# A change to a kernel

A Trainium2 kernel in raw Bass. Each change is traced through the code before it is run; then its result is given, and at the end why.

## The inputs

The reference program's inputs, by name, type and shape:

~~~text
x: float32 [32, 256, 128]
adj: float32 [32, 256, 256]
L0_gnn_W: float32 [128, 128]
L0_gnn_a: float32 [256, 1]
L1_gnn_w_se: float32 [3, 128]
L1_gnn_b_se: float32 [3]
L1_gnn_conv1_w: float32 [128, 128, 1]
L1_gnn_bn1_g: float32 [128]
L1_gnn_bn1_b: float32 [128]
L1_gnn_bn1_m: float32 [128]
L1_gnn_bn1_v: float32 [128]
L1_gnn_conv2_w: float32 [128, 128, 17]
L1_gnn_bn2_g: float32 [128]
L1_gnn_bn2_b: float32 [128]
L1_gnn_bn2_m: float32 [128]
L1_gnn_bn2_v: float32 [128]
L1_gnn_w_msg: float32 [128, 128]
L1_gnn_b_msg: float32 [128]
L1_gnn_w_ih: float32 [384, 256]
L1_gnn_b_ih: float32 [384]
L1_gnn_w_hh: float32 [384, 128]
L1_gnn_b_hh: float32 [384]
~~~

## The kernel

This version passes the check below. Parts that the changes do not touch are left out, as marked.

~~~python
import numpy as np
import concourse.bass as bass
from concourse import mybir
from contextlib import ExitStack
F32 = mybir.dt.float32
F32R = mybir.dt.float32r
BF16 = mybir.dt.bfloat16
I32 = mybir.dt.int32
ALU = mybir.AluOpType
ACT = mybir.ActivationFunctionType
AX = mybir.AxisListType
B, N, D = 32, 256, 128
PAIRS = B // 2
TAPS = 17
PAD = TAPS // 2
HALF = N // 2 + PAD
GATES = 3
S3 = 3
EPS = 1e-5
NEG = -9000000000000000.0
ALPHA = 0.2
RSQRT_SEED = 1597463007.0
FIRST_STEP, LAST_STEP = -2, PAIRS
LOOP_FROM, LOOP_TO = 2, PAIRS - 2
def kernel_body(nc, x, adj, W, a, w_se, b_se, conv1_w, bn1_g, bn1_b, bn1_m, bn1_v, conv2_w,
# ... lines 26 to 29 left out
    ROWS = [(w_se, 3), (bn1_g, 1), (bn1_b, 1), (bn1_m, 1), (bn1_v, 1), (bn2_g, 1), (bn2_b, 1),
            (bn2_m, 1), (bn2_v, 1), (b_ih, 3), (b_hh, 3)]
    C_SE, C_BN1, C_BN2, C_IH, C_HH = 0, 3, 7, 11, 14
    with ExitStack() as ctx:
        def sb(name, shape, dt=F32):
            return ctx.enter_context(nc.sbuf_tensor(name, shape, dt))
        def sem(name):
            return ctx.enter_context(nc.semaphore(name))
# ... lines 38 to 44 left out
        WT = sb("WT", [128, 128])
# ... lines 46 to 66 left out
        bnt = sb("bnt", [128, 2])
        bnscale = sb("bnscale", [128, 2])
        bnbias = sb("bnbias", [128, 2])
        gate_b = sb("gate_b", [128, 4])
# ... lines 71 to 127 left out
        diffL = sb("diffL", [128, 2, 2, HALF], F32R)
        xcu = sb("xcu", [128, 2 * N])
        ms = sb("ms", [128, 4, 132])
        msg = sb("msg", [128, 4, D])
# ... lines 132 to 140 left out
        affm = sb("affm", [128, 2, 2, N])
        nmpH = sb("nmpH", [128, 2 * N], F32R)
        nmpL = sb("nmpL", [128, 2 * N], F32R)
        xcp = sb("xcp", [128, 2 * N])
        hTb = sb("hTb", [128, 2 * N])
        xcH = sb("xcH", [128, 2 * N], F32R)
        xcL = sb("xcL", [128, 2 * N], F32R)
        tr = sb("tr", [128, 2 * N])
        tz = sb("tz", [128, 2 * N])
# ... lines 150 to 157 left out
        S = [ctx.enter_context(nc.psum_tensor(f"short{i}", [128, 512], F32)) for i in range(3)]
        P_conv2 = ctx.enter_context(nc.psum_tensor("P_conv2", [128, 512], F32))
        P_gate = [ctx.enter_context(nc.psum_tensor(f"P_gate{i}", [128, 512], F32)) for i in range(4)]
        P_r, P_z, P_ni, P_nh = P_gate
        P_hT = S[0]
        P_adjT = [S[1], S[2]]
        P_maskT = P_conv2[:, :].bitcast(BF16)
        P_c1 = P_nh
        P_ms = [P_ni, S[0]]
# ... lines 167 to 169 left out
        P_dist = [S[0], S[1]]
        P_odd = P_ni
        P_outT = S[2]
        P_nmp = S[0]
        rows_zero = sem("rows_zero")
        att_loaded = sem("att_loaded")
# ... lines 176 to 222 left out
        diffL_ready = sem("diffL_ready")
        odd_full = sem("odd_full")
        xcu_ready = sem("xcu_ready")
        ms_full = sem("ms_full")
        ms_ready = sem("ms_ready")
# ... lines 228 to 236 left out
        nmp_full = sem("nmp_full")
        nmpH_ready = sem("nmpH_ready")
        nmpL_ready = sem("nmpL_ready")
        conv2_full = sem("conv2_full")
        hTb_ready = sem("hTb_ready")
        xcp_ready = sem("xcp_ready")
        xcH_ready = sem("xcH_ready")
        xcL_ready = sem("xcL_ready")
        nh_full = sem("nh_full")
        nh_ready = sem("nh_ready")
# ... lines 247 to 265 left out
            def __init__(self, semaphore, per):
                self.sem, self.per = semaphore, per
            def start(self, pair):
                self.base, self.count = pair * self.per, 0
            def mark(self, ins):
                ins.then_inc(self.sem, 1)
                self.count += 1
                return self.base + self.count
            def end(self):
                assert self.count == self.per, (self.count, self.per)
        def steps(eng, body, prepare=None, loop_from=LOOP_FROM, loop_to=LOOP_TO):
            for s in range(FIRST_STEP, loop_from):
                body(s, s % 2, s // 2, s)
                if prepare and s == FIRST_STEP:
                    prepare()
            with eng.Fori(loop_from // 2, loop_to // 2) as i:
                for u in range(2):
                    body(2 * i + u, u, i, None)
            for s in range(loop_to, LAST_STEP + 1):
                body(s, s % 2, s // 2, s)
        def stages(at):
            if at is None:
                return True, True, True, True
            return (0 <= at + 2 < PAIRS, 0 <= at + 1 < PAIRS, 0 <= at < PAIRS, 0 <= at - 1 < PAIRS)
        def conv2_tap(k):
            return conv2_raw[:, :].rearrange("o (i k) -> o k i", k=TAPS)[:, k, :]
        CONV2_W = [conv2_tap(k) for k in range(TAPS)] + [conv2_sum[:, a, :] for a in range(TAPS // 2)]
        GROUPS = [(CONV2_W[k0:k0 + 4], w2H, w2L, k0) for k0 in range(0, len(CONV2_W), 4)]
# ... lines 294 to 296 left out
        PREP_BANKS = P_gate
        LAST_GROUPS = range(len(GROUPS) - len(PREP_BANKS), len(GROUPS))
        FIRST_GROUPS = range(0, LAST_GROUPS[0])
        SUM_GROUP = TAPS // 4
        PREP_STEP = -1
# ... lines 302 to 324 left out
            def step(s, u, half, at):
                if stages(at)[3]:
                    sp.wait_ge(x2_ready, s)
                    sp.dma_start(out_v[s - 1], x2[:, (u + 1) % 2]).then_inc(out_stored[(u + 1) % 2], 16)
                if at is None or 2 <= at + 3 < PAIRS:
                    sp.wait_ge(x1_ready, s + 2)
                    sp.dma_start(adj_sb[:, (u + 3) % 2], adj_v[s + 3]).then_inc(adj_loaded[(u + 3) % 2], 16)
                    sp.dma_start(x_sb[:, (u + 3) % 2], x_v[s + 3]).then_inc(x_loaded[(u + 3) % 2], 16)
# ... lines 333 to 336 left out
        def _(pool):
# ... lines 338 to 353 left out
            def step(s, u, half, at):
                front, mid, back, final = stages(at)
                p, q = s + 2, s + 1
                if final:
                    pool.wait_ge(ng_ready, s)
                    pool.tensor_tensor(hmn[:, :], hT[:, (u + 1) % 2, :], ng[:, :], ALU.subtract).then_inc(hmn_ready, 1)
                if back:
                    pool.wait_ge(c1_ready, s + 1)
                    pool.tensor_tensor(diff[:, :, 0, :], c1[:, :, 0, :], c1[:, :, 1, :], ALU.subtract)
                    pool.tensor_tensor(diff[:, :, 1, 0:HALF - 1], c1[:, :, 0, 1:HALF], c1[:, :, 1, 0:HALF - 1],
                                       ALU.subtract).then_inc(diff_ready, 1)
                    pool.wait_ge(feat_split, s + 1)
                    parts = feat[:, :, 0:12].rearrange("p t (a k) -> p t a k", a=2)[:, :, :, 0:S3]
# ... lines 367 to 369 left out
                    last.then_inc(feat_right, 1)
                if front:
                    chain0.start(p)
                    pool.wait_ge(seed0_ready, p + 1)
                    yy = seed0
                    for it in range(3):
# ... lines 376 to 383 left out
                        yy = rstd0
                    v = chain0.mark(pool.tensor_tensor(nr0[:, :], zeros[:, :], rstd0[:, :], ALU.subtract))
                    pool.wait_ge(chain0.sem, v)
                    pool.tensor_tensor(nmr0[:, :], nr0[:, :], mv0[:, :, 0], ALU.mult).then_inc(rstd0_ready, 1)
# ... lines 388 to 391 left out
                    pool.tensor_tensor(sprod[:, :, :], h0[:, :, :], wa[:, :, :], ALU.mult).then_inc(sprod_ready, 1)
                if front:
                    chainn.start(p)
                    pool.wait_ge(pexp_ready, p + 1)
                    v = chainn.mark(pool.tensor_tensor(pdiff[:, :], pexp[:, 0, :], pexp[:, 1, :], ALU.subtract))
                    chainn.end()
                    if mid:
# ... lines 399 to 407 left out
        def _(pe):
# ... lines 409 to 415 left out
            def prepare():
                pe.wait_ge(mid_loaded, 16 * (len(ROWS) + 4))
                pe.transpose(P_conv2[:, 0:128], conv1_raw[:, :], ident[:, :])
                pe.transpose(P_conv2[:, 128:256], msg_raw[:, :], ident[:, :])
                pe.transpose(P_conv2[:, 256:288], rows[:, :], ident[0:32, 0:32]).then_inc(prep_full, 1)
                prepare_back(FIRST_GROUPS)
            def prepare_back(groups):
                pe.wait_ge(back_loaded, 16 * 3)
                for g in groups:
                    if g == SUM_GROUP:
                        pe.wait_ge(sum_ready, 1)
                    if g >= len(PREP_BANKS):
                        pe.wait_ge(prep_dve, DVE0 + g - len(PREP_BANKS) + 1)
                    bank = PREP_BANKS[g % len(PREP_BANKS)]
                    for k, src in enumerate(GROUPS[g][0]):
                        last = pe.transpose(bank[:, 128 * k:128 * (k + 1)], src, ident[:, :])
                    last.then_inc(prep_full, 1)
            P_even = P_conv2[:, 0:N].rearrange("p (b n) -> p b n", b=2)
            P_next = P_conv2[:, N:2 * N].rearrange("p (b n) -> p b n", b=2)
            P_common = P_odd[:, 0:N].rearrange("p (b n) -> p b n", b=2)
            odd_src = (oddH[:, :, :], oddL[:, :, :])
            diff_src = [(diffH[:, :, c, :], diffL[:, :, c, :]) for c in range(2)]
            PARTS = [(TAPS + a if a < TAPS // 2 else TAPS - 1, odd_src, a, P_common) for a in range(TAPS // 2 + 1)]
            COMMON = len(PARTS)
            PARTS += [(2 * a, diff_src[0], a, P_even) for a in range(TAPS // 2 + 1)]
            PARTS += [(2 * a + 1, diff_src[1], a, P_next) for a in range(TAPS // 2)]
            def conv2(n0, n1):
                for n in range(n0, n1):
                    k, (high, low), a, result = PARTS[n]
                    first = n == 0 or PARTS[n - 1][3] is not result
                    end = n + 1 == len(PARTS) or PARTS[n + 1][3] is not result
                    for w, m in ((w2H, high), (w2H, low), (w2L, high)):
                        last = pe.matmul(result, w[:, k, :], m[:, :, a:a + N // 2], start=first and w is w2H and m is high,
                                         stop=end and w is w2L)
                    if n + 1 == COMMON:
                        last.then_inc(odd_full, 1)
                return last
            def passes(bank, wH, wL, mH, mL, start, stop):
                pe.matmul(bank, wH, mH, start=start, stop=False)
                pe.matmul(bank, wL, mH, start=False, stop=False)
                return pe.matmul(bank, wH, mL, start=False, stop=stop)
            def hidden(g, u):
                passes(P_gate[g][:, :], hhH[:, g, :], hhL[:, g, :], hTH[:, u, :], hTL[:, u, :], True, False)
            def gate(bank, g, source, mH, mL, start=False, stop=False):
                return passes(bank[:, :], ihH[:, 2 * g + source, :], ihL[:, 2 * g + source, :], mH, mL, start, stop)
            def step(s, u, half, at):
                front, mid, back, final = stages(at)
                q, uq = s + 1, (u + 1) % 2
                if back:
                    pe.wait_ge(h1_ready, s + 1)
                    if final:
                        pe.wait_ge(nmpL_ready, s)
                    for j in range(4):
                        last = pe.transpose(P_hT[:, 128 * j:128 * (j + 1)], h1[:, j, :], ident[:, :])
                    last.then_inc(hT_full, 1)
                if mid:
# ... lines 472 to 486 left out
                    if final:
                        pe.wait_ge(xcp_ready, s)
                    elif at == PREP_STEP:
                        pe.wait_ge(prep_dve, 2)
# ... lines 491 to 496 left out
                    last.then_inc(maskT_full, 1)
                if back:
                    if at == PREP_STEP + 1:
                        pe.wait_ge(prep_dve, DVE0 + len(GROUPS))
# ... lines 501 to 506 left out
                    pe.matmul(P_c1[:, :], w1H[:, :], hTL[:, u, :], start=False, stop=True).then_inc(c1_full, 1)
                    for i in range(2):
                        if i == 1:
                            pe.wait_ge(hT_whole, s + 1)
                        for j in range(2):
                            tok = slice(128 * (2 * i + j), 128 * (2 * i + j + 1))
                            last = passes(P_ms[i][:, 132 * j:132 * (j + 1)], hTH[:, u, tok], hTL[:, u, tok],
                                          w_msH[:, :], w_msL[:, :], True, True)
                        last.then_inc(ms_full, 1)
                    hidden(0, u)
                if mid:
                    pe.wait_ge(maskT_ready, q + 1)
                    pe.wait_ge(h0_ready, q + 1)
                    if at == PREP_STEP:
                        pe.wait_ge(prep_dve, DVE0 + len(FIRST_GROUPS))
                    for b in range(2):
                        n = 0
                        for hj in range(2):
                            for part in (h0H, h0L):
                                last = pe.matmul(P_zT[:, 256 * b:256 * (b + 1)], part[:, 2 * b + hj, :],
                                                 maskT[:, b, hj, :], start=(n == 0), stop=(n == 3))
                                n += 1
                    last.then_inc(zT_full, 1)
                if back:
                    pe.wait_ge(c1_ready, s + 1)
                    passes(P_nh[:, :], hhH[:, 2, :], hhL[:, 2, :], hTH[:, u, :], hTL[:, u, :],
                           True, True).then_inc(nh_full, 1)
                    pe.wait_ge(oddL_ready, s + 1)
                    pe.wait_ge(ms_ready, 2 * s + 1)
                    conv2(0, 2)
                    pe.wait_ge(feat_ready, s + 1)
                    for j in range(4):
                        last = pe.transpose(P_feat[:, 128 * j:128 * (j + 1)], feat[:, j, :], ident[:, :])
                    last.then_inc(feat_full, 1)
                    conv2(2, 3)
                if mid:
                    pe.wait_ge(zT_ready, q + 1)
                    pe.wait_ge(adjT_ready, 2 * q + 2)
                    for j in range(4):
                        last = pe.matmul(P_y[:, 128 * j:128 * (j + 1)], zT[:, j, :], W_sb[:, :],
                                         start=True, stop=True)
                    last.then_inc(y_full, 1)
                if at == PREP_STEP:
                    prepare_back(LAST_GROUPS)
                if back:
                    pe.wait_ge(lr_ready, s + 1)
                    r_v = rT[:, :, :].rearrange("k (b h) n -> k b (h n)", b=2)
                    for b in range(2):
                        for hm in range(2):
                            last = pe.matmul(P_dist[b][:, 256 * hm:256 * (hm + 1)], lT[:, 2 * b + hm, :],
                                             r_v[:, b, :], start=True, stop=True)
                        last.then_inc(dist_full, 1)
                    conv2(3, 6)
                if final:
                    pe.wait_ge(og_ready, s)
                    if mid:
                        pe.wait_ge(y_ready, q + 1)
                    o_v = og[:, :].rearrange("p (b c h) -> p b h c", b=2, h=2)
                    for b in range(2):
                        for h in range(2):
                            j = 2 * b + h
                            last = pe.transpose(P_outT[:, 128 * j:128 * (j + 1)], o_v[:, b, h, :], ident[:, :])
                    last.then_inc(outT_full, 1)
                if back:
                    conv2(6, COMMON)
                    pe.wait_ge(diffL_ready, s + 1)
                    conv2(COMMON, 18)
                    pe.wait_ge(msg_ready, s + 1)
                    pe.wait_ge(affm_ready, 2 * s + 2)
                    for b in range(2):
                        for hm in range(2):
                            last = pe.matmul(P_nmp[:, 256 * b:256 * (b + 1)], msg[:, 2 * b + hm, :],
                                             affm[:, b, hm, :], start=(hm == 0), stop=(hm == 1))
                    last.then_inc(nmp_full, 1)
                    conv2(18, len(PARTS)).then_inc(conv2_full, 1)
                    if mid:
                        pe.wait_ge(zT_ready, q + 1)
                    hidden(1, u)
                    pe.wait_ge(nmpL_ready, s + 1)
                    gate(P_r, 0, 1, nmpH[:, :], nmpL[:, :])
                    gate(P_z, 1, 1, nmpH[:, :], nmpL[:, :])
                    pe.wait_ge(xcu_ready, s + 1)
                    gate(P_ni, 2, 1, nmpH[:, :], nmpL[:, :], start=True)
                    pe.wait_ge(xcL_ready, s + 1)
                    gate(P_r, 0, 0, xcH[:, :], xcL[:, :], stop=True).then_inc(r_full, 1)
                    gate(P_z, 1, 0, xcH[:, :], xcL[:, :], stop=True).then_inc(z_full, 1)
                    gate(P_ni, 2, 0, xcH[:, :], xcL[:, :], stop=True).then_inc(ni_full, 1)
            steps(pe, step, prepare)
        @block.scalar
        def _(act):
            def copy(dst, src, scale=1.0):
                return act.activation(dst, src, ACT.Copy, scale=scale)
            act.wait_ge(prep_full, 1)
            copy(WT[:, :], S[0][:, 0:128]).then_inc(prep_act, 1)
# ... lines 601 to 604 left out
            def prepare():
                act.wait_ge(prep_full, 3)
                copy(w1H[:, :], P_conv2[:, 0:128])
                copy(w_msH[:, 0:D + S3], P_conv2[:, 128:256 + S3]).then_inc(prep_act, 1)
                prepare_back(FIRST_GROUPS)
            def prepare_back(groups):
                for g in groups:
                    sources, high, _, k0 = GROUPS[g]
                    bank = PREP_BANKS[g % len(PREP_BANKS)]
                    act.wait_ge(prep_full, FULL0 + g + 1)
                    if high is hhH:
                        copy(hhH[:, 0:2, :], bank[:, 0:256])
                        last = copy(hhH[:, 2, :], bank[:, 256:384], scale=0.5)
                    else:
                        last = copy(high[:, k0:k0 + len(sources), :], bank[:, 0:128 * len(sources)])
                    last.then_inc(prep_act, 1)
            def step(s, u, half, at):
                front, mid, back, final = stages(at)
                q, uq = s + 1, (u + 1) % 2
                if back:
                    act.wait_ge(hT_full, s + 1)
                    copy(hTH[:, u, :].rearrange("p (b c h) -> p b h c", b=2, h=2),
# ... lines 627 to 630 left out
                if mid:
                    act.wait_ge(maskT_full, q + 1)
                    copy(maskT[:, :, :, :], P_maskT).then_inc(maskT_ready, 1)
                if back:
                    act.wait_ge(c1_full, s + 1)
                    act.activation(c1[:, :, :, PAD // 2:PAD // 2 + N // 2].rearrange("p b h i -> p b i h"),
                                   P_c1[:, :].rearrange("p (b i h) -> p b i h", b=2, h=2), ACT.Relu,
                                   bias=bnbias[:, 0:1], scale=bnscale[:, 0:1]).then_inc(c1_ready, 1)
                    act.wait_ge(c1_ready, s + 1)
                    copy(oddH[:, :, :], c1[:, :, 1, :]).then_inc(oddH_ready, 1)
                if mid:
                    for b in range(2):
                        act.wait_ge(adjT_full, 2 * q + 1 + b)
                        copy(adjT[:, uq, b, :, :].rearrange("m hm (c hn) -> m hm hn c", hn=2),
                             P_adjT[b][:, :].rearrange("m (hm hn c) -> m hm hn c", hm=2, hn=2)).then_inc(adjT_ready, 1)
                if back:
                    act.wait_ge(diff_ready, s + 1)
                    copy(diffH[:, :, :, :], diff[:, :, :, :]).then_inc(diffH_ready, 1)
                if mid:
                    act.wait_ge(zT_full, q + 1)
                    copy(zT[:, :, :], P_zT[:, :]).then_inc(zT_ready, 1)
                if back:
                    act.wait_ge(feat_full, s + 1)
                    copy(lT[:, :, :], P_feat[0:32, :])
                    copy(rT[:, :, :], P_feat[32:64, :]).then_inc(lr_ready, 1)
                if back:
                    act.wait_ge(ms_ready, 2 * s + 2)
                    act.activation(msg[:, :, :], ms[:, :, 0:D], ACT.Relu).then_inc(msg_ready, 1)
                    for b in range(2):
                        act.wait_ge(dist_full, 2 * s + 1 + b)
                        act.activation(aff[:, b, :, :], P_dist[b][:, :], ACT.Exp).then_inc(aff_ready, 1)
                if mid:
                    act.wait_ge(y_ready, q + 1)
                    act.activation(yexp[:, :], y[:, :], ACT.Exp).then_inc(yexp_ready, 1)
                if at == PREP_STEP:
                    prepare_back(LAST_GROUPS)
                if back:
                    act.wait_ge(hT_whole, s + 1)
                    act.activation(hTb[:, :], hT[:, u, :], ACT.Identity, bias=bnbias[:, 1:2]).then_inc(hTb_ready, 1)
                if front:
                    act.wait_ge(mask_made, s + 3)
                    for j in range(4):
                        last = act.activation(junk_b[:, j, :], mask[:, u, j, :], ACT.Copy, accum_out=deg[:, j:j + 1])
                    last.then_inc(deg_ready, 1)
                    act.wait_ge(rstd0_ready, s + 3)
                    for j in range(4):
                        last = act.activation(h0[:, j, :], x_sb[:, u, j, :], ACT.Relu, bias=nmr0[:, j:j + 1],
                                              scale=rstd0[:, j:j + 1])
                    last.then_inc(h0_whole, 1)
                    act.wait_ge(h0_whole, s + 3)
                    copy(h0H[:, :, :], h0[:, :, :]).then_inc(h0H_ready, 1)
                if back:
                    act.wait_ge(nmp_full, s + 1)
                    copy(nmpH[:, :], P_nmp[:, :]).then_inc(nmpH_ready, 1)
                    act.wait_ge(nh_full, s + 1)
                    act.activation(nh[:, :], P_nh[:, :], ACT.Identity, bias=gate_b[:, 2:3]).then_inc(nh_ready, 1)
                if front:
                    act.wait_ge(sdiff_ready, s + 3)
                    act.activation(pexp[:, :, :], sdiff[:, :, :], ACT.Exp).then_inc(pexp_ready, 1)
                if back:
                    act.wait_ge(xcp_ready, s + 1)
                    act.activation(xcH[:, :], xcp[:, :], ACT.Relu).then_inc(xcH_ready, 1)
                    act.wait_ge(r_full, s + 1)
                    act.activation(tr[:, :], P_r[:, :], ACT.Tanh, bias=gate_b[:, 0:1], scale=0.5).then_inc(tr_ready, 1)
                    act.wait_ge(z_full, s + 1)
                    act.activation(tz[:, :], P_z[:, :], ACT.Tanh, bias=gate_b[:, 1:2], scale=0.5).then_inc(tz_ready, 1)
            steps(act, step, prepare)
        @block.vector
        def _(dve):
            n = [0]
            def link(ins):
                n[0] += 1
                ins.then_inc(prep_chain, 1)
                dve.wait_ge(prep_chain, n[0])
            dve.memset(w_msH[:, 131:132].bitcast(F32), 0.0)
            dve.memset(w_msL[:, 131:132].bitcast(F32), 0.0)
            dve.memset(b_ms[:, 131:132], 0.0)
            dve.wait_ge(prep_full, 1)
            dve.wait_ge(prep_act, 1)
            link(dve.tensor_copy(a_cols[:, :], S[0][:, 128:130]))
            link(dve.tensor_tensor(asum[:, :], a_cols[:, 0:1], a_cols[:, 1:2], ALU.add))
            dve.tensor_copy(a_bc[:, :], asum[:, 0:1].to_broadcast([128, 128])).then_inc(prep_dve, 1)
            def prepare():
                dve.wait_ge(prep_full, 3)
                dve.wait_ge(back_loaded, 16 * 3)
                taps = conv2_raw[:, :].rearrange("o (i k) -> o k i", k=TAPS)[:, 0:TAPS - 1, :]
                taps = taps.rearrange("o (a h) i -> o h a i", h=2)
                dve.tensor_tensor(conv2_sum[:, :, :], taps[:, 0], taps[:, 1], ALU.add).then_inc(sum_ready, 1)
                dve.wait_ge(prep_act, 2)
                dve.tensor_tensor(w1L[:, :], P_conv2[:, 0:128], w1H[:, :].bitcast(F32), ALU.subtract)
                dve.tensor_tensor(w_msL[:, 0:D + S3], P_conv2[:, 128:256 + S3], w_msH[:, 0:D + S3].bitcast(F32),
                                  ALU.subtract)
                dve.tensor_copy(cols[:, :], P_conv2[:, 256:288]).then_inc(prep_dve, 1)
                dve.wait_ge(prep_dve, 2)
                prepare_back(FIRST_GROUPS)
# ... lines 726 to 728 left out
                for _ in range(3):
                    link(dve.scalar_tensor_tensor(bnt[:, :], bnr[:, :], -0.5, bnr[:, :], ALU.mult, ALU.mult))
                    link(dve.tensor_tensor(bnt[:, :], bnt[:, :], bnv[:, :], ALU.mult))
                    link(dve.scalar_tensor_tensor(bnr[:, :], bnt[:, :], 1.5, bnr[:, :], ALU.add, ALU.mult))
                link(dve.tensor_tensor(bnscale[:, :], bn[:, 0, :], bnr[:, :], ALU.mult))
                link(dve.tensor_tensor(bnt[:, :], bn[:, 2, :], bnscale[:, :], ALU.mult))
                link(dve.tensor_tensor(bnbias[:, :], bn[:, 1, :], bnt[:, :], ALU.subtract))
                link(dve.tensor_tensor(gate_b[:, 0:2], cols[:, C_IH:C_IH + 2], cols[:, C_HH:C_HH + 2], ALU.add))
                link(dve.tensor_scalar(gate_b[:, 0:2], gate_b[:, 0:2], 0.5, None, ALU.mult))
# ... lines 738 to 740 left out
            def prepare_back(groups):
                for g in groups:
                    sources, high, low, k0 = GROUPS[g]
                    bank = PREP_BANKS[g % len(PREP_BANKS)][:, :].rearrange("p (k o) -> p k o", o=128)
                    dve.wait_ge(prep_act, ACT0 + g + 1)
                    if high is hhH:
                        dve.tensor_tensor(hhL[:, 0:2, :], bank[:, 0:2, :], hhH[:, 0:2, :].bitcast(F32), ALU.subtract)
                        last = dve.scalar_tensor_tensor(hhL[:, 2, :], bank[:, 2, :], 0.5, hhH[:, 2, :].bitcast(F32),
                                                        ALU.mult, ALU.subtract)
                    else:
                        k1 = k0 + len(sources)
                        last = dve.tensor_tensor(low[:, k0:k1, :], bank[:, 0:len(sources), :],
                                                 high[:, k0:k1, :].bitcast(F32), ALU.subtract)
                    last.then_inc(prep_dve, 1)
            cf, cm = Chain(front_chain, 12), Chain(mid_chain, 16)
            cb, ce = Chain(back_chain, 4), Chain(final_chain, 1)
            def step(s, u, half, at):
                front, mid, back, final = stages(at)
                p, up = s + 2, u
                q, uq = s + 1, (u + 1) % 2
                e, ue = s - 1, (u + 1) % 2
                if final:
                    dve.wait_ge(ni_full, e + 1)
                    dve.wait_ge(rn_ready, e + 1)
                    dve.tensor_tensor(npre[:, :], rn[:, :], P_ni[:, :], ALU.add).then_inc(npre_ready, 1)
                if back:
                    cb.start(s)
                    dve.wait_ge(hT_ready, s + 1)
                    dve.tensor_tensor(hTL[:, u, :].rearrange("p (b c h) -> p b h c", b=2, h=2),
                                      P_hT[:, :].rearrange("p (b h c) -> p b h c", b=2, h=2),
                                      hTH[:, u, :].bitcast(F32).rearrange("p (b c h) -> p b h c", b=2, h=2),
                                      ALU.subtract).then_inc(hTL_ready, 1)
                    dve.tensor_copy(hT[:, u, :].rearrange("p (b c h) -> p b h c", b=2, h=2),
                                    P_hT[:, :].rearrange("p (b h c) -> p b h c", b=2, h=2)).then_inc(hT_whole, 1)
                if front:
                    cf.start(p)
                    dve.wait_ge(x_loaded[up], 16 * (half + 1) + 16)
# ... lines 778 to 792 left out
                    dve.tensor_scalar(seed0[:, :].bitcast(I32), var0[:, :].bitcast(I32), -0.5, RSQRT_SEED,
                                      ALU.mult, ALU.add).then_inc(seed0_ready, 1)
                if back:
                    dve.wait_ge(oddH_ready, s + 1)
                    dve.tensor_tensor(oddL[:, :, :], c1[:, :, 1, :], oddH[:, :, :].bitcast(F32), ALU.subtract).then_inc(oddL_ready, 1)
                    dve.wait_ge(ms_full, 2 * s + 1)
                    dve.tensor_tensor(ms[:, 0:2, :], P_ms[0][:, 0:264].rearrange("p (j c) -> p j c", j=2),
                                      b_ms[:, :].unsqueeze(1).to_broadcast([128, 2, 132]), ALU.add).then_inc(ms_ready, 1)
                    dve.wait_ge(ms_full, 2 * s + 2)
                    dve.tensor_tensor(ms[:, 2:4, :], P_ms[1][:, 0:264].rearrange("p (j c) -> p j c", j=2),
                                      b_ms[:, :].unsqueeze(1).to_broadcast([128, 2, 132]), ALU.add).then_inc(ms_ready, 1)
                    dve.wait_ge(ms_ready, 2 * s + 2)
                    s_bc = ms[:, :, D:D + S3].unsqueeze(2).to_broadcast([128, 4, 2, S3])
                    vm = cb.mark(dve.tensor_copy(
                        feat[:, :, 0:6].rearrange("p t (a k) -> p t a k", a=2).bitcast(F32R), s_bc))
# ... lines 808 to 810 left out
                    dve.tensor_tensor(feat[:, :, 6:12].rearrange("p t (a k) -> p t a k", a=2), s_bc,
                                      feat[:, :, 0:6].rearrange("p t (a k) -> p t a k", a=2),
                                      ALU.subtract).then_inc(feat_split, 1)
                    dve.wait_ge(cb.sem, vq)
                    vq = cb.mark(dve.reduce_sum(nsq[:, :], sq[:, :, :], AX.X))
                    dve.wait_ge(cb.sem, vq)
                    both = feat[:, :, 12:80].rearrange("p t (a k) -> p t a k", a=2)
                    nsq_bc = nsq[:, :].unsqueeze(2).to_broadcast([128, 4, 2])
                    vm = cb.mark(dve.tensor_copy(both[:, :, :, 0].bitcast(F32R), nsq_bc))
                    dve.wait_ge(feat_right, s + 1)
                    dve.wait_ge(cb.sem, vm)
                    dve.tensor_tensor(both[:, :, :, 1], nsq_bc, both[:, :, :, 0], ALU.subtract).then_inc(feat_ready, 1)
                    dve.wait_ge(diffH_ready, s + 1)
                    dve.tensor_tensor(diffL[:, :, :, :], diff[:, :, :, :], diffH[:, :, :, :].bitcast(F32),
                                      ALU.subtract).then_inc(diffL_ready, 1)
                if final:
                    ce.start(e)
                    dve.wait_ge(hmn_ready, e + 1)
                    dve.wait_ge(tz_ready, e + 1)
                    v = ce.mark(dve.scalar_tensor_tensor(zw[:, :], tz[:, :], 1.0, hmn[:, :], ALU.add, ALU.mult))
                    dve.wait_ge(ce.sem, v)
                    dve.scalar_tensor_tensor(og[:, :], zw[:, :], 0.5, ng[:, :], ALU.mult, ALU.add).then_inc(og_ready, 1)
                    ce.end()
                if mid:
                    cm.start(q)
                    dve.wait_ge(y_full, q + 1)
                    dve.tensor_tensor(y[:, :].rearrange("p (j f) -> p j f", j=4),
                                      P_y[:, :].rearrange("p (j f) -> p j f", j=4),
                                      rden[:, uq, :].unsqueeze(2).to_broadcast([128, 4, D]), ALU.mult).then_inc(y_ready, 1)
                if back:
                    for b in range(2):
                        dve.wait_ge(aff_ready, 2 * s + 1 + b)
                        dve.tensor_tensor(affm[:, b, :, :], aff[:, b, :, :], adjT[:, u, b, :, :], ALU.mult).then_inc(affm_ready, 1)
                if final:
                    dve.wait_ge(outT_full, e + 1)
                    if at is None or at >= 3:
                        dve.wait_ge(out_stored[ue], 16 * (half - 1 + u))
                    dve.tensor_tensor(x2[:, ue], P_outT[:, :].rearrange("p (j f) -> p j f", j=4), x1[:, ue],
                                      ALU.add).then_inc(x2_ready, 1)
                if mid:
                    dve.wait_ge(y_ready, q + 1)
                    v = cm.mark(dve.scalar_tensor_tensor(xsum[:, :, :], y[:, :].rearrange("p (j f) -> p j f", j=4), 0.0,
                                                         x_sb[:, uq], ALU.max, ALU.add))
                    dve.wait_ge(yexp_ready, q + 1)
                    v = cm.mark(dve.tensor_scalar(eneg[:, :, :], yexp[:, :].rearrange("p (j f) -> p j f", j=4), 1.0, -1.0,
                                                  ALU.min, ALU.add))
                    dve.wait_ge(cm.sem, v)
                    dve.tensor_tensor(x1[:, uq], xsum[:, :, :], eneg[:, :, :], ALU.add).then_inc(x1_ready, 1)
                    dve.wait_ge(x1_ready, q + 1)
                    for j in range(4):
                        v = dve.bn_stats(st1[:, j, :], x1[:, uq, j, :])
                    v = cm.mark(v)
                if front:
                    dve.wait_ge(deg_ready, p + 1)
                    dve.tensor_scalar(some[:, 0, :], deg[:, :], 0.0, None, ALU.is_gt)
                if mid:
                    dve.wait_ge(cm.sem, v)
                if front:
                    vs = cf.mark(dve.tensor_scalar(some[:, 1, :], deg[:, :], float(N), None, ALU.is_ge))
                if mid:
                    for j in range(4):
                        v = dve.bn_aggr(mv1[:, j, :], st1[:, j, :])
                    v = cm.mark(v)
                if front:
                    dve.wait_ge(cf.sem, vs)
                    vfill = cf.mark(dve.tensor_scalar(fill[:, :, :], some[:, :, :], -1.0, -NEG, ALU.add, ALU.mult))
                if mid:
                    dve.wait_ge(cm.sem, v)
                    v = cm.mark(dve.tensor_scalar(var1[:, :], mv1[:, :, 1], EPS, None, ALU.add))
                    vg = cm.mark(dve.tensor_tensor(g1[:, :, :], x1[:, uq], mv1[:, :, 0].unsqueeze(2).to_broadcast([128, 4, D]),
                                                   ALU.subtract))
                    dve.wait_ge(cm.sem, v)
                    v = cm.mark(dve.tensor_scalar(seed1[:, :].bitcast(I32), var1[:, :].bitcast(I32), -0.5, RSQRT_SEED,
                                                  ALU.mult, ALU.add))
                    for it in range(3):
                        old, new = (seed1, yb1, seed1)[it], (yb1, seed1, rstd1)[it]
                        dve.wait_ge(cm.sem, v)
                        v = cm.mark(dve.scalar_tensor_tensor(ya1[:, :], old[:, :], -0.5, old[:, :], ALU.mult, ALU.mult))
                        dve.wait_ge(cm.sem, v)
                        v = cm.mark(dve.tensor_tensor(ya1[:, :], ya1[:, :], var1[:, :], ALU.mult))
                        dve.wait_ge(cm.sem, v)
                        v = cm.mark(dve.scalar_tensor_tensor(new[:, :], ya1[:, :], 1.5, old[:, :], ALU.add, ALU.mult))
                    dve.wait_ge(cm.sem, v)
                    dve.scalar_tensor_tensor(h1[:, :, :], g1[:, :, :], 0.0,
                                             rstd1[:, :].unsqueeze(2).to_broadcast([128, 4, D]),
                                             ALU.max, ALU.mult).then_inc(h1_ready, 1)
                    cm.end()
                if at == PREP_STEP:
                    prepare_back(LAST_GROUPS)
                if front:
                    dve.wait_ge(sprod_ready, p + 1)
                    v = cf.mark(dve.reduce_sum(srow[:, :], sprod[:, :, :], AX.X))
                    dve.wait_ge(h0H_ready, p + 1)
                    dve.tensor_tensor(h0L[:, :, :], h0[:, :, :], h0H[:, :, :].bitcast(F32), ALU.subtract).then_inc(h0_ready, 1)
                    dve.wait_ge(cf.sem, v)
                    v = cf.mark(dve.scalar_tensor_tensor(erow[:, :], srow[:, :], ALPHA, srow[:, :], ALU.mult, ALU.max))
                    dve.wait_ge(cf.sem, v)
                    v = cf.mark(dve.tensor_tensor(cand[:, :, :], some[:, :, :],
                                                  erow[:, :].unsqueeze(1).to_broadcast([128, 2, 4]), ALU.mult))
                    dve.wait_ge(cf.sem, v)
                    v = cf.mark(dve.tensor_tensor(cand[:, :, :], cand[:, :, :], fill[:, :, :], ALU.add))
                    dve.wait_ge(cf.sem, v)
                    v = cf.mark(dve.tensor_tensor(rmax[:, :], cand[:, 0, :], cand[:, 1, :], ALU.max))
                    dve.wait_ge(cf.sem, v)
                    dve.tensor_tensor(sraw[:, 0, :], erow[:, :], rmax[:, :], ALU.subtract)
                    v = cf.mark(dve.tensor_scalar(sraw[:, 1, :], rmax[:, :], -1.0, NEG, ALU.mult, ALU.add))
                    dve.wait_ge(cf.sem, v)
                    dve.tensor_scalar(sdiff[:, :, :], sraw[:, :, :], 0.0, None, ALU.min).then_inc(sdiff_ready, 1)
                if back:
                    dve.wait_ge(hTb_ready, s + 1)
                    dve.wait_ge(odd_full, s + 1)
                    dve.scalar_tensor_tensor(xcu[:, :].rearrange("p (n h) -> p n h", h=2),
                                             P_odd[:, 0:N].unsqueeze(2).to_broadcast([128, N, 2]), bnscale[:, 1:2],
                                             hTb[:, :].rearrange("p (n h) -> p n h", h=2),
                                             ALU.mult, ALU.add).then_inc(xcu_ready, 1)
                    dve.wait_ge(nmpH_ready, s + 1)
                    dve.tensor_tensor(nmpL[:, :], P_nmp[:, :], nmpH[:, :].bitcast(F32), ALU.subtract).then_inc(nmpL_ready, 1)
                    dve.wait_ge(xcu_ready, s + 1)
                    dve.wait_ge(conv2_full, s + 1)
                    dve.scalar_tensor_tensor(xcp[:, :].rearrange("p (n h) -> p n h", h=2),
                                             P_conv2[:, :].rearrange("p (h n) -> p n h", h=2), bnscale[:, 1:2],
                                             xcu[:, :].rearrange("p (n h) -> p n h", h=2),
                                             ALU.mult, ALU.add).then_inc(xcp_ready, 1)
                if front:
                    dve.wait_ge(dsum_ready, p + 1)
                    vd = cf.mark(dve.scalar_tensor_tensor(den[:, :], pexp[:, 1, :], float(N), dsum[:, :], ALU.mult, ALU.add))
                    dve.wait_ge(cf.sem, vd)
                    dve.reciprocal(rden[:, up, :], den[:, :])
                    cf.end()
                if back:
                    dve.wait_ge(xcH_ready, s + 1)
                    dve.scalar_tensor_tensor(xcL[:, :], xcp[:, :], 0.0, xcH[:, :].bitcast(F32),
                                             ALU.max, ALU.subtract).then_inc(xcL_ready, 1)
                    dve.wait_ge(nh_ready, s + 1)
                    dve.wait_ge(tr_ready, s + 1)
                    dve.scalar_tensor_tensor(rn[:, :], tr[:, :], 1.0, nh[:, :], ALU.add, ALU.mult).then_inc(rn_ready, 1)
                    cb.end()
            steps(dve, step, prepare, loop_from=LOOP_FROM + 2)
NAMES = ["x", "adj", "L0_gnn_W", "L0_gnn_a", "L1_gnn_w_se", "L1_gnn_b_se", "L1_gnn_conv1_w", "L1_gnn_bn1_g",
         "L1_gnn_bn1_b", "L1_gnn_bn1_m", "L1_gnn_bn1_v", "L1_gnn_conv2_w", "L1_gnn_bn2_g", "L1_gnn_bn2_b",
         "L1_gnn_bn2_m", "L1_gnn_bn2_v", "L1_gnn_w_msg", "L1_gnn_b_msg", "L1_gnn_w_ih", "L1_gnn_b_ih",
         "L1_gnn_w_hh", "L1_gnn_b_hh"]
def kernel(**inputs):
    import concourse.bacc as bacc
    from concourse.bass_utils import run_bass_kernel_spmd
    nc = bacc.Bacc("TRN2", target_bir_lowering=False, num_devices=1)
    arrays, args = {}, []
    for name in NAMES:
        v = np.ascontiguousarray(inputs[name])
        arrays[f"in_{name}"] = v
        args.append(nc.dram_tensor(f"in_{name}", v.shape, mybir.dt.from_np(v.dtype), kind="ExternalInput").ap())
    args.append(nc.dram_tensor("out_x", (B, N, D), F32, kind="ExternalOutput").ap())
    kernel_body(nc, *args)
    result = run_bass_kernel_spmd(nc, [arrays], core_ids=[0])
    return result.results[0]["out_x"]
~~~

## The check

Each version is built for the chip and then run in the instruction-level simulator with its race detector on. The run must end, and the outputs must be finite and agree with the reference within bounds. A version can fail by a data race, a semaphore race, a deadlock, NaN or inf, wrong values, a read of memory that it has not written, or a refusal by the build. The simulator fills memory that was never written with NaN and refuses most reads of bytes that still belong to an earlier tile.

## Change 1, to the kernel above

~~~diff
--- before.py
+++ after.py
@@ -533,12 +533,12 @@
                            True, True).then_inc(nh_full, 1)
                     pe.wait_ge(oddL_ready, s + 1)
                     pe.wait_ge(ms_ready, 2 * s + 1)
-                    conv2(0, 2)
+                    conv2(0, 3)
                     pe.wait_ge(feat_ready, s + 1)
                     for j in range(4):
                         last = pe.transpose(P_feat[:, 128 * j:128 * (j + 1)], feat[:, j, :], ident[:, :])
                     last.then_inc(feat_full, 1)
-                    conv2(2, 3)
+                    conv2(3, 5)
                 if mid:
                     pe.wait_ge(zT_ready, q + 1)
                     pe.wait_ge(adjT_ready, 2 * q + 2)
@@ -556,7 +556,7 @@
                             last = pe.matmul(P_dist[b][:, 256 * hm:256 * (hm + 1)], lT[:, 2 * b + hm, :],
                                              r_v[:, b, :], start=True, stop=True)
                         last.then_inc(dist_full, 1)
-                    conv2(3, 6)
+                    conv2(5, 7)
                 if final:
                     pe.wait_ge(og_ready, s)
                     if mid:
@@ -568,7 +568,7 @@
                             last = pe.transpose(P_outT[:, 128 * j:128 * (j + 1)], o_v[:, b, h, :], ident[:, :])
                     last.then_inc(outT_full, 1)
                 if back:
-                    conv2(6, COMMON)
+                    conv2(7, COMMON)
                     pe.wait_ge(diffL_ready, s + 1)
                     conv2(COMMON, 18)
                     pe.wait_ge(msg_ready, s + 1)
@@ -847,6 +847,13 @@
                         dve.wait_ge(out_stored[ue], 16 * (half - 1 + u))
                     dve.tensor_tensor(x2[:, ue], P_outT[:, :].rearrange("p (j f) -> p j f", j=4), x1[:, ue],
                                       ALU.add).then_inc(x2_ready, 1)
+                if back:
+                    dve.wait_ge(hTb_ready, s + 1)
+                    dve.wait_ge(odd_full, s + 1)
+                    dve.scalar_tensor_tensor(xcu[:, :].rearrange("p (n h) -> p n h", h=2),
+                                             P_odd[:, 0:N].unsqueeze(2).to_broadcast([128, N, 2]), bnscale[:, 1:2],
+                                             hTb[:, :].rearrange("p (n h) -> p n h", h=2),
+                                             ALU.mult, ALU.add).then_inc(xcu_ready, 1)
                 if mid:
                     dve.wait_ge(y_ready, q + 1)
                     v = cm.mark(dve.scalar_tensor_tensor(xsum[:, :, :], y[:, :].rearrange("p (j f) -> p j f", j=4), 0.0,
@@ -897,9 +904,23 @@
                     cm.end()
                 if at == PREP_STEP:
                     prepare_back(LAST_GROUPS)
+                if back:
+                    dve.wait_ge(nmpH_ready, s + 1)
+                    dve.tensor_tensor(nmpL[:, :], P_nmp[:, :], nmpH[:, :].bitcast(F32), ALU.subtract).then_inc(nmpL_ready, 1)
+                    dve.wait_ge(xcu_ready, s + 1)
+                    dve.wait_ge(conv2_full, s + 1)
+                    dve.scalar_tensor_tensor(xcp[:, :].rearrange("p (n h) -> p n h", h=2),
+                                             P_conv2[:, :].rearrange("p (h n) -> p n h", h=2), bnscale[:, 1:2],
+                                             xcu[:, :].rearrange("p (n h) -> p n h", h=2),
+                                             ALU.mult, ALU.add).then_inc(xcp_ready, 1)
                 if front:
                     dve.wait_ge(sprod_ready, p + 1)
                     v = cf.mark(dve.reduce_sum(srow[:, :], sprod[:, :, :], AX.X))
+                if back:
+                    dve.wait_ge(xcH_ready, s + 1)
+                    dve.scalar_tensor_tensor(xcL[:, :], xcp[:, :], 0.0, xcH[:, :].bitcast(F32),
+                                             ALU.max, ALU.subtract).then_inc(xcL_ready, 1)
+                if front:
                     dve.wait_ge(h0H_ready, p + 1)
                     dve.tensor_tensor(h0L[:, :, :], h0[:, :, :], h0H[:, :, :].bitcast(F32), ALU.subtract).then_inc(h0_ready, 1)
                     dve.wait_ge(cf.sem, v)
@@ -916,21 +937,6 @@
                     v = cf.mark(dve.tensor_scalar(sraw[:, 1, :], rmax[:, :], -1.0, NEG, ALU.mult, ALU.add))
                     dve.wait_ge(cf.sem, v)
                     dve.tensor_scalar(sdiff[:, :, :], sraw[:, :, :], 0.0, None, ALU.min).then_inc(sdiff_ready, 1)
-                if back:
-                    dve.wait_ge(hTb_ready, s + 1)
-                    dve.wait_ge(odd_full, s + 1)
-                    dve.scalar_tensor_tensor(xcu[:, :].rearrange("p (n h) -> p n h", h=2),
-                                             P_odd[:, 0:N].unsqueeze(2).to_broadcast([128, N, 2]), bnscale[:, 1:2],
-                                             hTb[:, :].rearrange("p (n h) -> p n h", h=2),
-                                             ALU.mult, ALU.add).then_inc(xcu_ready, 1)
-                    dve.wait_ge(nmpH_ready, s + 1)
-                    dve.tensor_tensor(nmpL[:, :], P_nmp[:, :], nmpH[:, :].bitcast(F32), ALU.subtract).then_inc(nmpL_ready, 1)
-                    dve.wait_ge(xcu_ready, s + 1)
-                    dve.wait_ge(conv2_full, s + 1)
-                    dve.scalar_tensor_tensor(xcp[:, :].rearrange("p (n h) -> p n h", h=2),
-                                             P_conv2[:, :].rearrange("p (h n) -> p n h", h=2), bnscale[:, 1:2],
-                                             xcu[:, :].rearrange("p (n h) -> p n h", h=2),
-                                             ALU.mult, ALU.add).then_inc(xcp_ready, 1)
                 if front:
                     dve.wait_ge(dsum_ready, p + 1)
                     vd = cf.mark(dve.scalar_tensor_tensor(den[:, :], pexp[:, 1, :], float(N), dsum[:, :], ALU.mult, ALU.add))
@@ -938,9 +944,6 @@
                     dve.reciprocal(rden[:, up, :], den[:, :])
                     cf.end()
                 if back:
-                    dve.wait_ge(xcH_ready, s + 1)
-                    dve.scalar_tensor_tensor(xcL[:, :], xcp[:, :], 0.0, xcH[:, :].bitcast(F32),
-                                             ALU.max, ALU.subtract).then_inc(xcL_ready, 1)
                     dve.wait_ge(nh_ready, s + 1)
                     dve.wait_ge(tr_ready, s + 1)
                     dve.scalar_tensor_tensor(rn[:, :], tr[:, :], 1.0, nh[:, :], ALU.add, ALU.mult).then_inc(rn_ready, 1)
~~~

### Trace

1. The hunks, in order.
   - PE, first and second: `conv2(0, 2)`, `conv2(2, 3)` become `conv2(0, 3)`, `conv2(3, 5)`. Bank P_ni, sources oddH/oddL.
   - PE, third and fourth: `conv2(3, 6)`, `conv2(6, COMMON)` become `conv2(5, 7)`, `conv2(7, COMMON)`.
   - DVE: the xcu block (hTb_ready, odd_full, P_odd) moves up behind x2.
   - DVE: nmpL and xcp (nmpH_ready, conv2_full, P_nmp, P_conv2) move ahead of the sprod reduction.
   - DVE: xcL (wait xcH_ready) moves between srow and h0L, ahead of the sdiff block.
   - DVE: the last two hunks remove the old places. The rn part stays last.

2. PE ranges. COMMON = 17 // 2 + 1 = 9. The calls now cover 0-2, 3-4, 5-6, 7-8, then 9-17 and 18-25. Every index appears once and in order, so `first` and `end` keep their values and `if n + 1 == COMMON` fires once, at n = 8. Parts 0-8 read only oddH/oddL; `pe.wait_ge(oddL_ready, s + 1)` precedes them, and oddL follows the oddH wait on DVE. P_ni also holds P_ms[0]; `pe.wait_ge(ms_ready, 2 * s + 1)` closes that overlap.

3. Can the early xcu be reached at s = 0? It needs hTb_ready 1 and odd_full 1. ACT issues hTb after msg, aff, yexp; yexp needs y_ready 2, which DVE gives before affm. PE reaches `conv2(7, COMMON)` after P_dist, and at s = 0 final is false, so no og or outT stands between. At a middle step s = 5, PE also waits og_ready 5 and y_ready 7, both produced by DVE before x2. So xcu is reachable; its reads of P_odd and hTb stand behind both waits.

4. Can nmpL be reached? nmpH on ACT stands behind mask_made 3, rstd0_ready 3 and h0_whole at s = 0. The rstd0 chain on Pool starts from seed0_ready 3, which DVE posts early in the same step. The producer of mask_made is left out, so that part cannot be checked. PE gives nmp_full after affm_ready 2 and msg_ready 1, both earlier. The printed lines show no block here.

5. Is xcp reachable? conv2_full comes from `conv2(18, len(PARTS))` after nmp, with no new wait on PE. xcp_ready then becomes 1 at s = 0. `dve.wait_ge(xcu_ready, s + 1)` travelled with the block, so the same-engine read of xcu remains ordered.

6. Is xcL reachable at its new place? DVE now reads, in order:
   - `dve.wait_ge(xcH_ready, s + 1)`, then xcL;
   - h0L, erow, cand, rmax, sraw;
   - `...sdiff...).then_inc(sdiff_ready, 1)`.

   xcH_ready is posted by ACT only, at `act.activation(xcH[:, :], xcp[:, :], ACT.Relu).then_inc(xcH_ready, 1)`. The ACT lines in front of it in the same step are `act.wait_ge(sdiff_ready, s + 3)` and pexp, under `if front`.

7. Numbers for that pair. Step s = -2 has front only, p = 0: DVE skips xcL and sdiff_ready becomes 1; ACT's wait for 1 passes. Step s = -1 has front and mid, p = 1: sdiff_ready becomes 2, ACT's wait for 2 passes. Step s = 0 has front (p = 2) and back. ACT finishes nmpH and nh, then needs sdiff_ready 3. DVE has posted 2, and its third increment sits behind `wait_ge(xcH_ready, 1)`. xcH_ready is still 0, as its first increment is behind ACT's wait.

8. Could anything release it? The only printed increment of sdiff_ready is the DVE line. ACT's lines are not touched by the diff, so pexp still precedes xcH. Before the change DVE produced sdiff ahead of xcL, which kept this pair acyclic. The Trainium skill's PSUM page says the ScalarE and VectorE queues are strict FIFO, so neither engine takes later work past a blocked wait. The cycle is ACT: sdiff_ready -> pexp -> xcH; DVE: xcH_ready -> xcL -> sdiff.

9. Remaining places. At s = 0 PE then stands at `pe.wait_ge(xcL_ready, 1)` before the gates' last parts, so r_full never comes. No new operand type or engine appears, so no refusal follows from the printed lines. The xcL read of xcp stands behind xcH_ready, which itself follows xcp_ready.

10. Weighing. The early xcu, nmpL and xcp have their waits, and the PE regrouping preserves accumulation order. The xcL move puts DVE's sdiff behind ACT's xcH while ACT's xcH is behind sdiff. This is met at the first step with both front and back, s = 0, on every schedule. No earlier fault was found. The forecast is a deadlock.

Verdict before the run: it deadlocks (chance of passing: 2 in 100).

### Result

The version deadlocked.

~~~text
DeadlockException: Deadlock detected!
simulate(): machine quiescent with 47 timeline(s) still parked — deadlock:
  core 0 I-1905: parked on SemWait { wait: SyncWait { sync_type: semaphore, id: 128, ant_name: Some("sdiff_ready"), wait_mode: sem_ge_imm, wait_value: Some(3), wait_reg: None }, receive_overhead_ns: 8 }
  core 0 I-2499: parked on SemWait { wait: SyncWait { sync_type: semaphore, id: 172, ant_name: Some("xcH_ready"), wait_mode: sem_ge_imm, wait_value: Some(1), wait_reg: None }, receive_overhead_ns: 7 }
[cut]
~~~

## Trying a fix

Step 7 of the trace found this fault at s = 0: `I-1905` is ACT waiting for `sdiff_ready` 3, and `I-2499` is DVE waiting for `xcH_ready` 1. Issuing xcH before pexp on ACT breaks the cycle and keeps the early xcL on DVE.

~~~diff
--- before.py
+++ after.py
@@ -685,10 +685,11 @@
                     act.wait_ge(nh_full, s + 1)
                     act.activation(nh[:, :], P_nh[:, :], ACT.Identity, bias=gate_b[:, 2:3]).then_inc(nh_ready, 1)
+                if back:
+                    act.wait_ge(xcp_ready, s + 1)
+                    act.activation(xcH[:, :], xcp[:, :], ACT.Relu).then_inc(xcH_ready, 1)
                 if front:
                     act.wait_ge(sdiff_ready, s + 3)
                     act.activation(pexp[:, :, :], sdiff[:, :, :], ACT.Exp).then_inc(pexp_ready, 1)
                 if back:
-                    act.wait_ge(xcp_ready, s + 1)
-                    act.activation(xcH[:, :], xcp[:, :], ACT.Relu).then_inc(xcH_ready, 1)
                     act.wait_ge(r_full, s + 1)
                     act.activation(tr[:, :], P_r[:, :], ACT.Tanh, bias=gate_b[:, 0:1], scale=0.5).then_inc(tr_ready, 1)
~~~

ACT now needs only `xcp_ready` for xcH, and DVE posts it before the sprod reduction, xcL and sdiff. pexp still precedes the `r_full` wait, and every count stays the same. DVE's `ni_full` wait protects the old xcH from being overwritten while PE reads it. The remaining risk is a dependency in the left-out Pool lines, or a race among the moved blocks that the deadlock hid. Both look unlikely. Chance of passing: 91 in 100.

The patched version passed the check.

The run confirms that the patched version ends with right values and no reported race; it was not run on a chip. The patch cures the fault and keeps the early xcL. It gives up issuing pexp ahead of xcH's wait on `xcp_ready`. The forecast's "needs only `xcp_ready`" is too narrow: `nmp_full` and `nh_full` stand ahead of xcH on ACT. Moving xcL back behind sdiff on DVE would also break the cycle.

## Why change 1 failed

Two in-order engines deadlock when each waits for an increment that the other will post only after its own wait has passed. Before the change, DVE posted sdiff ahead of xcL, and that kept ACT's order harmless.

A chip would hang too (not run): the PSUM page of the Trainium skill calls the ScalarE and VectorE queues strict FIFO, and the hang page names unsatisfiable semaphore waits as a cause.

The trace in hindsight. The forecast of a deadlock was right. Steps 6 to 8 decided it.

Step 1 is false in its hunk count: "PE, third and fourth" names hunks, but PE has three, and the first holds both `conv2(0, 3)` and `conv2(3, 5)`. Nothing rests on it.

Step 4 left mask_made open because its producer is not printed. A wait on `sdiff_ready` for 3 shows ACT already past mask_made 3, nmpH and nh at s = 0. A wait on `xcH_ready` for 1 shows DVE past the early xcu, nmpL and xcp, which settles the reachability in steps 3 to 5 for that step. The patched version passed, so these moves block at no other step either.

To carry over. When a block with a wait is moved ahead of another block on one in-order engine, check whether the engine that meets that wait first waits, directly or through another engine, for the block now delayed. Check it at the first step where both stages are active.
